# A change to a kernel

A Trainium2 kernel in raw Bass. Each change is traced through the code before it is run; then its result is given, and at the end why.

## The inputs

The reference program's inputs, by name, type and shape:

~~~text
L0_attn_x: float32 [8, 256, 128]
L0_attn_Wz: float32 [128, 128]
L0_attn_bz: float32 [128]
L0_attn_Wh: float32 [128, 128]
L0_attn_bh: float32 [128]
L0_ffn_Wqkv: float32 [6, 128, 3072]
L0_ffn_q_scale: float32 [6, 64]
L0_ffn_k_scale: float32 [6, 64]
L0_ffn_Wo: float32 [6, 1024, 128]
L0_ffn_ln_g: float32 [6, 128]
L0_ffn_ln_b: float32 [6, 128]
L0_ffn_W1: float32 [6, 128, 682]
L0_ffn_b1: float32 [6, 682]
L0_ffn_W2: float32 [6, 341, 128]
L0_ffn_b2: float32 [6, 128]
L1_attn_Wqa: float32 [128, 64]
L1_attn_Wqb: float32 [64, 128]
L1_attn_Wkva: float32 [128, 32]
L1_attn_Wkvb: float32 [32, 64]
L1_attn_Wout: float32 [128, 128]
L1_attn_bout: float32 [128]
L1_ffn_W1: float32 [8, 128, 512]
L1_ffn_b1: float32 [8, 512]
L1_ffn_W2: float32 [8, 512, 128]
L1_ffn_b2: float32 [8, 128]
L1_ffn_Wg: float32 [128, 8]
L1_ffn_bg: float32 [8]
~~~

## The kernel

This version passes the check below. Parts that the changes do not touch are left out, as marked.

~~~python
import math
from contextlib import ExitStack
import numpy as np
import concourse.bass as bass
from concourse import mybir
from concourse.bass import ds
F32 = mybir.dt.float32
BF16 = mybir.dt.bfloat16
I32 = mybir.dt.int32
U32 = mybir.dt.uint32
ALU = mybir.AluOpType
ACT = mybir.ActivationFunctionType
AX = mybir.AxisListType
P = 128
D = 128
NB, SEQ = 8, 256
NT = SEQ // P
DEPTH = 6
# ... lines 19 to 32 left out
NE, DFF = 8, 512
EC = DFF // P
TILES = NB * NT
NSLOT = 2
ROWN = D + 4
# ... lines 38 to 61 left out
class Signal:
    def __init__(self, sem, per=1, credit=0):
        self.sem, self.per, self.credit = sem, per, credit
    def after(self, n, k=None):
        return (n + self.credit) * self.per + (self.per if k is None else k) if self.per > 1 else n + self.credit + 1
    def start(self, eng):
        if self.credit:
            eng.sem_inc(self.sem, self.credit * self.per)
def steps(eng, count, lag):
    for s in range(lag):
        yield s, (lambda d, s=s: s >= d)
# ... lines 73 to 75 left out
        yield s, (lambda d, s=s: s - d < count)
def mixed_kernel(nc, A, out):
    with ExitStack() as ctx:
        def sb(name, shape, dt=F32):
            return ctx.enter_context(nc.sbuf_tensor(name, shape, dt))
        def sig(name, per=1, credit=0):
            return Signal(ctx.enter_context(nc.semaphore(name)), per, credit)
        bank = [ctx.enter_context(nc.psum_tensor(f"bank{i}", [P, 512], F32)) for i in range(8)]
        const = sb("const", [P, CONST_N])
        def cst(name):
            a, b = CONST_COLS[name]
            return const[:, a:b] if b <= CONST_N else late_const[:, a - CONST_N:b - CONST_N]
        ident = cst("ident")
# ... lines 89 to 93 left out
        xT = sb("xT", [P, NB * SEQ])
        uT = sb("uT", [P, NB * SEQ])
        lns = sb("lns", [P, SEQ])
# ... lines 97 to 135 left out
        w2 = sb("w2", [P, FC, D])
        lngb = sb("lngb", [P, 2])
        b1c = sb("b1c", [P, 2, FC])
        b2c = sb("b2c", [P, 1])
        gs = sb("gs", [P, FC, SEQ])
# ... lines 141 to 147 stand in the diff
        conesb = sb("conesb", [P, GRP, 32])
        cnb = sb("cnb", [P, KVH, GRP])
        late = kBD[:, :, :, :, :].rearrange("p h q e k -> p (h q e k)")
        ckm = late[:, 0:2048].rearrange("p (j k) -> p j k", j=2 * GRP)
        ct = late[:, 2048:3072].rearrange("p (m k) -> p m k", m=2)
        cq = late[:, 3072:3584]
# ... lines 154 to 156 left out
        late = attT[:, :, :].rearrange("p c k -> p (c k)")
        con, crd = late[:, 0:SEQ], late[:, SEQ:2 * SEQ]
# ... lines 159 to 166 left out
        dix, dixf = sb("dix", [P, NT, 8], U32), sb("dixf", [P, NSLOT, NT])
        ddiff, dexp, dden = sb("ddiff", [P, NT]), sb("dexp", [P, NT]), sb("dden", [P, NT])
        dwT = xn1[0:NE, :]
        late_const = kr[:, :, :, :].rearrange("p u h d -> p (u h d)")[:, 0:LATE_N]
        wA = sb("wA", [P, NB * NT, NE])
        acc = sb("acc", [P, NB * SEQ])
        late = vBD[:, :, :, :, :, :].rearrange("p h w e q d -> p (h w e q d)")
        we = late.rearrange("p (e m f) -> p e m f", e=NE, m=2)
        b1e = sb("b1e", [P, NE, EC])
        late = kBD[:, :, :, :, :].rearrange("p h q e k -> p (h q e k)")
# ... lines 177 to 182 left out
        late = ob[:, :, :, :].rearrange("p m h d -> p (m h d)")
        b1buf = [late[:, EC * k:EC * (k + 1)] for k in range(3)]
        ybase = late[:, 16:16 + NBUF]
        yidx = ybase.bitcast(U32)
# ... lines 187 to 193 stand in the diff
        count = late[:, 224:224 + NE]
        xg = [x[:, :, :, :].rearrange("p m h d -> p (m h d)")[:, 0:NSLOT * NT * ROWN].rearrange("p (m t c) -> p m t c", m=NSLOT, t=NT)
              for x in (t1, t2)]
        xnG = uT[:, 0:SEQ]
        gst, gmv, gve, gy = wst[:, 0:NT, :], wmv[:, 0:NT, :], wve[:, 0:NT], wy[:, 0:NT]
        late = pr[:, :, :, :].rearrange("p m h d -> p (m h d)")
        over = late[:, 256:256 + NE * TILES].rearrange("p (e k) -> p e k", e=NE)
        ntile = late[:, 384:384 + NE]
# ... lines 202 to 218 left out
        ln_in = sig("ln_in", credit=1)
        ln_t1 = sig("ln_t1", credit=1)
        ln_tok = sig("ln_tok", credit=1)
        ln_stats = sig("ln_stats", credit=1)
# ... lines 223 to 253 left out
        add_u = sig("add_u")
        cswap = sig("cswap")
        lat_mm, lat_ev, c_pq, c_pk, c_pv = (sig(x, credit=2) for x in ("lat_mm", "lat_ev", "c_pq", "c_pk", "c_pv"))
        c_mq, c_mk, c_cq, c_ck, cv_ev, c_cv = (sig(x, credit=2) for x in ("c_mq", "c_mk", "c_cq", "c_ck", "cv_ev", "c_cv"))
        c_ckm = sig("c_ckm", per=2)
        c_s, c_max, c_exp, c_pt = (sig(x, credit=12) for x in ("c_s", "c_max", "c_exp", "c_pt"))
        c_pta, c_ptd = sig("c_pta", credit=6), sig("c_ptd", credit=6)
        c_vz, c_one = sig("c_vz"), sig("c_one")
# ... lines 262 to 268 stand in the diff
        d_ln, d_ch, d_tab = sig("d_ln", per=LN_STEPS), sig("d_ch", per=GATE_STEPS, credit=1), sig("d_tab")
        g_rs, g_back, g_out = sig("g_rs", per=2), sig("g_back"), sig("g_out")
        xg_set, xg_sent = sig("xg_set", per=2), sig("xg_sent", per=16 * NSLOT * NT)
# ... lines 272 to 290 left out
        LN_C = DEPTH * NB
        def hold(eng):
            eng.sem_inc(held.sem, 1)
# ... lines 294 to 313 left out
        def wide_rsqrt(pool, w):
            pool.wait_ge(w_mv.sem, w_mv.after(w))
            pool.tensor_scalar(wve[:, :], wmv[:, :, 1], EPS, 1.0, ALU.add, ALU.mult).then_inc(w_rs.sem, 1)
# ... lines 317 to 326 left out
        def ln_turn_in(pe, i, src, dst):
            pe.wait_ge(ln_in.sem, ln_in.after(i))
            pe.wait_ge(ln_tok.sem, ln_tok.after(i - 1))
            for t in range(NT):
                mm = pe.transpose(dst[:, t * P:(t + 1) * P], src[:, t * P:(t + 1) * P], ident)
            mm.then_inc(ln_t1.sem, 1)
        def ln_keep(act, i, src, dst):
            act.wait_ge(ln_t1.sem, ln_t1.after(i))
            act.wait_ge(ln_stats.sem, ln_stats.after(i - 1))
            act.activation(dst, src, ACT.Copy).then_inc(ln_tok.sem, 1)
        def ln_turn_out(pe, i, dst):
            pe.wait_ge(ln_stats.sem, ln_stats.after(i))
# ... lines 339 to 342 left out
        def ln_moments(dve, i, src):
            dve.wait_ge(ln_tok.sem, ln_tok.after(i))
# ... lines 345 to 353 left out
        def ln_rsqrt(pool, i):
            pool.wait_ge(ln_mv.sem, ln_mv.after(i))
            pool.wait_ge(ln_stats.sem, ln_stats.after(i - 1))
            hold(pool)
            pool.tensor_scalar(lnve[:, :], lnmv[:, :, 1], EPS, 1.0, ALU.add, ALU.mult).then_inc(ln_ve.sem, 1)
            pool.wait_ge(ln_ve.sem, ln_ve.after(i))
            pool.tensor_tensor(lny[:, :], lnve[:, :], mhalf[:, 0:NT], ALU.pow).then_inc(ln_rs.sem, 1)
        def ln_normalise(dve, i, src):
# ... lines 362 to 366 left out
            ins.then_inc(ln_stats.sem, 1)
        def ln_negate(pool, i):
            pool.wait_ge(ln_rs.sem, ln_rs.after(i))
            hold(pool)
            pool.tensor_scalar(lnve[:, :], lnmv[:, :, 0], -1.0, 0.0, ALU.mult, ALU.add).then_inc(ln_ng.sem, 1)
            pool.wait_ge(ln_ng.sem, ln_ng.after(i, 1))
            pool.tensor_tensor(lnnb[:, :], lnve[:, :], lny[:, :], ALU.mult).then_inc(ln_ng.sem, 1)
        def ln_scale(act, i):
# ... lines 375 to 377 left out
            ins.then_inc(ln_stats.sem, 1)
        def seq_cols(b, n=SEQ, off=0):
            return ds(b * SEQ + off, n) if not isinstance(b, int) else slice(b * SEQ + off, b * SEQ + off + n)
        def shifted_copy(pool, dst, b, part, n):
            h = D // 2
            pool.tensor_copy(dst[:, 1:SEQ], uT[:, seq_cols(b, SEQ - 1)]).then_inc(part.sem, 1)
# ... lines 384 to 447 left out
        def layers_pe(pe):
            pe.matmul(bank[5][:, :], ident, cst("rot"), start=True, stop=True).then_inc(s_set.sem, 1)
# ... lines 450 to 628 left out
        def norms(dve, i):
# ... lines 630 to 632 left out
            def link(ins):
                nonlocal k
                k += 1
                ins.then_inc(nr.sem, 1)
                if k < NR_STEPS:
                    dve.wait_ge(nr.sem, nr.after(i, k))
# ... lines 639 to 646 left out
        def layers_dve(dve):
            for i, j, live, has, unit in units(dve):
# ... lines 649 to 665 left out
                if has(F_P):
                    _, slot, n = unit(F_P)
                    par = slot % 2
# ... lines 669 to 672 left out
                if j == UPB and live(2):
                    m = i - 2
                    for c in range(FC):
                        dve.wait_ge(g_act.sem, g_act.after(m, c + 1))
                        dve.scalar_tensor_tensor(out=hT[0:FSZ[c], c, :], in0=up[c][0:FSZ[c], 0:SEQ],
                                                 scalar=b1c[0:FSZ[c], 0, c:c + 1], in1=gs[0:FSZ[c], c, :],
                                                 op0=ALU.add, op1=ALU.mult).then_inc(h_mul.sem, 1)
# ... lines 680 to 686 left out
                if has(F_P):
                    _, slot, n = unit(F_P)
                    par = slot % 2
                    dve.wait_ge(o_mm.sem, o_mm.after(n))
                    dve.wait_ge(p_inv.sem, p_inv.after(n))
                    dve.tensor_tensor(ob[:, par], bank[7][:, :].rearrange("p (h d) -> p h d", h=HH),
                                      rinv[:, par, :].unsqueeze(2).broadcast_to([P, HH, DH]), ALU.mult).then_inc(o_norm.sem, 1)
                if has(F_Q):
                    _, slot, n = unit(F_Q)
                    dve.wait_ge(sq_half.sem, sq_half.after(n))
                    dve.tensor_reduce(ss[:, slot, :], sqh[:, :, :], AX.X, ALU.add).then_inc(ss_red.sem, 1)
# ... lines 698 to 710 left out
        def turn_tables(pool, i):
            pool.wait_ge(ld_rot.sem, ld_rot.after(i >> 3))
            pool.wait_ge(k_mul.sem, k_mul.after(UPB * i - 1))
            for t in range(NT):
                ins = pool.tensor_tensor(rot[:, t], rot_base[:, t], qks[:, :, :], ALU.mult)
            ins.then_inc(tabs.sem, 1)
        def layers_pool(pool):
# ... lines 718 to 721 left out
            for i, j, live, has, unit in units(pool):
# ... lines 723 to 725 left out
                if j == UPB and live(-1):
                    pool.wait_ge(v_mm.sem, v_mm.after(UPB * i + UPB - 1))
                    pool.wait_ge(f_res.sem, f_res.after(i + 1 - NB))
                    hold(pool)
                    shifted_copy(pool, xs, (i + 1) & 7, xs_part, i + 1).then_inc(xs_in.sem, 1)
                if has(F_T):
                    it, slot, n = unit(F_T)
                    pool.wait_ge(nr.sem, nr.after(it))
                    for r, add, norm, half in ((qr, q_add, q_norm, 0), (kr, k_add, k_norm, 1)):
                        x = r[:, slot].rearrange("p (h d) -> p h d", d=DH) if half == 0 else r[:, slot]
                        pool.wait_ge(add.sem, add.after(n))
                        pool.tensor_tensor(x, x, rn[:, slot, half * HH:(half + 1) * HH].unsqueeze(2).broadcast_to([P, HH, DH]),
                                           ALU.mult).then_inc(norm.sem, 1)
                if j == 1 and live(2):
                    m = i - 2
                    pool.wait_ge(u_res.sem, u_res.after(2 * m + 1))
                    pool.wait_ge(ln_t1.sem, ln_t1.after(m - 1))
                    hold(pool)
                    shifted_copy(pool, lns, m & 7, ln_part, m).then_inc(ln_in.sem, 1)
# ... lines 745 to 767 left out
        def load_rot(sp, layer):
            half = DH // 2
            sp.wait_ge(tabs.sem, tabs.after(layer * NB - 1))
            hold(sp)
            for m, name in ((0, "L0_ffn_q_scale"), (2, "L0_ffn_k_scale")):
                v = load_row(layer, name)
                sp.dma_start(qks[:, m, :], v.broadcast_to([P, DH])).then_inc(ld_rot.sem, 16)
                sp.dma_start(qks[:, m + 1, 0:half], v[:, half:DH].broadcast_to([P, half])).then_inc(ld_rot.sem, 16)
                sp.dma_start(qks[:, m + 1, half:DH], v[:, 0:half].broadcast_to([P, half])).then_inc(ld_rot.sem, 16)
        def load_qkv(sp, layer, h):
            sp.wait_ge(v_mm.sem, v_mm.after((layer * NB - 1) * UPB + 2 * h + 1))
# ... lines 779 to 782 left out
        def load_wo(sp, layer, h):
            sp.wait_ge(y_mm.sem, y_mm.after((layer * NB - 1) * 2 + h))
# ... lines 785 to 787 left out
        def load_up(sp, layer):
            sp.wait_ge(h_mul.sem, h_mul.after(layer * NB - 1))
# ... lines 790 to 799 left out
        def load_down(sp, layer):
            sp.wait_ge(f_res.sem, f_res.after(layer * NB - 1))
# ... lines 802 to 808 left out
        def blank_rows(sp, part):
            n = NROWS // P // BLANKS
            dst = rows.rearrange("(r p) c -> p r c", p=P)[:, part * n:(part + 1) * n, :]
            sp.dma_start(dst, blank.unsqueeze(1).broadcast_to([P, n, ROWN])).then_inc(ld_late.sem, 16)
# ... lines 813 to 848 left out
        def layers_sp(sp):
# ... lines 850 to 853 left out
            with sp.Fori(0, DEPTH - 1) as layer:
                layer_sp(sp, layer, False)
            layer_sp(sp, DEPTH - 1, True)
        def tail_loads(sp):
            def load(dst, src, **how):
                sp.dma_start(dst, src, **how).then_inc(ld_tail.sem, 16)
            load(wqa[:, :], A["L1_attn_Wqa"])
            load(wqb[:, 0, :], A["L1_attn_Wqb"])
# ... lines 862 to 868 stand in the diff
            load(bgb[:, :], A["L1_ffn_bg"].rearrange("(o e) -> o e", o=1).broadcast_to([P, NE]))
        def swap_weights(dve):
            dve.wait_ge(ld_tail.sem, 16 * TAIL_LOADS)
            dve.tensor_copy(wvb[:, :].rearrange("k (r d) -> k r d", r=KVH), wkvn[:, :, :, 1])
            dve.tensor_copy(wkb[:, 0, :].rearrange("k (r j d) -> k r j d", r=KVH, j=GRP),
                            wkvn[:, :, :, 0].unsqueeze(2).broadcast_to([KVL, KVH, GRP, QD])).then_inc(cswap.sem, 1)
# ... lines 875 to 879 left out
        def xcols(t):
            return xT[:, t * P:(t + 1) * P]
# ... lines 882 to 930 left out
        def gru_dve(dve):
# ... lines 932 to 936 left out
            for g in range(NGR):
                dve.wait_ge(x_turned.sem, g + 1)
                dve.tensor_copy(xT[:, g * GW:(g + 1) * GW], bank[g][:, :]).then_inc(x_kept.sem, 1)
            dve.wait_ge(x_kept.sem, NGR)
            dve.wait_ge(ld_gru.sem, 16 * 4)
            def scan(g):
# ... lines 943 to 945 left out
                dve.tensor_scalar(za, zs, -1.0, 1.0, ALU.mult, ALU.add).then_inc(gru_a.sem, 1)
                dve.scalar_tensor_tensor(out=zb, in0=bank[2 * (g % 2) + 1][:, :], scalar=bzh[:, 1:2], in1=zs,
                                         op0=ALU.add, op1=ALU.mult).then_inc(gru_b.sem, 1)
# ... lines 949 to 970 left out
            wide_normalise(dve, 1, xtok, wnorm)
        QUADS = ((0, 0, GRP, 1), (1, 0, 2, 2), (1, 2, 2, 2))
# ... lines 973 to 1002 stand in the diff
        def gate_normalise(dve, c, p, again):
            dve.wait_ge(g_rs.sem, g_rs.after(c))
            if again:
                dve.wait_ge(xg_sent.sem, xg_sent.after(c - 2))
            for t in range(NT):
                ins = dve.tensor_scalar(xg[p][:, 0, t, 0:D], tokens(c)[:, t, :], gmv[:, t, 0:1], gy[:, t:t + 1],
                                        ALU.subtract, ALU.mult)
            ins.then_inc(d_ln.sem, 1)
# ... lines 1011 to 1021 stand in the diff
            for t in range(NT):
                mm = pe.transpose(bank[2][:, t * P:(t + 1) * P], xg[p][:, 0, t, 0:D], ident)
            mm.then_inc(g_back.sem, 1)
        def choose_logits(pe, g):
            pe.wait_ge(g_out.sem, g_out.after(g))
            pe.wait_ge(d_ch.sem, d_ch.after(g - 1, PLACE))
            for t in range(NT):
                mm = pe.matmul(bank[3][:, t * NE:(t + 1) * NE], xnG[:, t * P:(t + 1) * P], wg[:, :], start=True, stop=True)
# ... lines 1030 to 1043 stand in the diff
        def choose_bias(dve, g):
            dve.wait_ge(d_lmm.sem, d_lmm.after(g))
            link(dve, dve.tensor_tensor(dlg[:, :, :], bank[3][:, 0:NT * NE].rearrange("p (t e) -> p t e", t=NT),
                                        bgb[:, :].unsqueeze(1).broadcast_to([P, NT, NE]), ALU.add), g, LOGIT)
# ... lines 1048 to 1085 stand in the diff
                    pool.indirect_dma_start(rows[:, :], bass.IndirectOffsetOnAxis(ap=slot_u[p][:, k:k + 1], axis=0),
                                            xg[p][:, m, t, :], None).then_inc(xg_sent.sem, 16)
        def lat_pe(pe):
            low, high = bank[0][:, 0:SEQ], bank[0][:, SEQ:2 * SEQ]
# ... lines 1090 to 1106 left out
            def turns(a, m, g):
                for r in range(KVH):
                    G = NG * a + KVH * m + r
# ... lines 1110 to 1119 stand in the diff
                        mm = pe.transpose(bank[2 + r % 2][:, q * P:(q + 1) * P], cp[:, r, q * P:(q + 1) * P], ident)
                    mm.then_inc(c_pt.sem, 1)
            def values(a, m):
                t, j0, nh, nk = QUADS[m]
                n = NQ * a + m
                pe.wait_ge(c_pta.sem, c_pta.after(2 * n + 1))
                pe.wait_ge(c_ptd.sem, c_ptd.after(2 * n + 1))
# ... lines 1127 to 1129 left out
                for x in range(4):
                    j, kb = j0 + x // nk, x % nk
                    for o, ones in ((0, False), (SEQ, True)):
                        for r in range(KVH):
                            mm = pe.matmul(bank[1][32 * r:32 * r + 32, o + t * P:o + (t + 1) * P],
                                           conesb[:, j, :] if ones else cvj[:, kb, r, j, :], cpT[r][:, x * P:(x + 1) * P],
                                           start=(m == 0 and x == 0 and not ones), stop=(x == 3), skip_group_check=True)
                mm.then_inc(c_o.sem, 1)
            pe.wait_ge(ld_tail.sem, 16 * TAIL_LOADS)
# ... lines 1139 to 1168 stand in the diff
                            if live(0):
                                pe.wait_ge(ln_tok.sem, ln_tok.after(LN_C + s))
                            for t in range(NT):
                                mm = pe.matmul(high[:, t * 32:(t + 1) * 32], ckva[:, t * P:(t + 1) * P], wvb[:, :], start=True, stop=True)
                            mm.then_inc(c_pv.sem, 1)
                    if m == 1:
                        if live(0):
                            if live(1):
                                pe.wait_ge(cv_ev.sem, cv_ev.after(a))
                            ln_turn_out(pe, LN_C + s, high)
                        if live(1):
                            values(a, 0)
                        if live(2):
                            pe.wait_ge(c_nrm.sem, c_nrm.after(c))
                            if live(0):
                                pe.wait_ge(ln_out.sem, ln_out.after(LN_C + s))
                            elif live(1):
# ... lines 1186 to 1193 stand in the diff
                            pe.wait_ge(lat_ev.sem, lat_ev.after(s))
                            for x in range(2):
                                mm = pe.matmul(bank[0][:, x * SEQ:(x + 1) * SEQ], wkb[:, x, :], ckva[:, :], start=True, stop=True)
# ... lines 1197 to 1206 left out
                    if m == 1 and live(0):
                        pe.wait_ge(ln_out.sem, ln_out.after(LN_C + s))
                        if live(2):
                            pe.wait_ge(c_res.sem, c_res.after(c))
                        pe.matmul(low[0:QL, :], wqa[:, :], xnT[:, :], start=True, stop=True)
# ... lines 1212 to 1218 stand in the diff
                    if m == 0 and live(3):
                        act.wait_ge(g_back.sem, g_back.after(s - 3))
                        act.wait_ge(d_lmm.sem, d_lmm.after(s - 4))
# ... lines 1222 to 1228 left out
                    for r in range(KVH):
# ... lines 1230 to 1240 left out
                        if r == 0 and m == 1 and live(0):
                            act.wait_ge(ln_t2.sem, ln_t2.after(LN_C + s))
                            act.wait_ge(lat_mm.sem, lat_mm.after(s - 1))
                            act.activation(xnT[:, :], bank[0][:, SEQ:2 * SEQ], ACT.Copy).then_inc(ln_out.sem, 1)
                    if m == 2 and live(3):
                        act.wait_ge(d_ch.sem, d_ch.after(s - 3, DIFF))
                        act.activation(dexp[:, :], ddiff[:, :], ACT.Exp).then_inc(d_e.sem, 1)
                    if live(1):
# ... lines 1249 to 1253 left out
                        for r in (0, 2):
                            act.wait_ge(c_pt.sem, c_pt.after(NG * a + KVH * m + r))
# ... lines 1256 to 1271 stand in the diff
                        ln_normalise(dve, LN_C + s, tokens(s))
                    if live(1):
                        for r in range(KVH):
                            G = NG * a + KVH * m + r
# ... lines 1276 to 1281 stand in the diff
                        if live(2):
                            dve.wait_ge(c_o.sem, c_o.after(NQ * c + 2))
                            dve.reciprocal(crd, bank[1][:, SEQ:2 * SEQ]).then_inc(c_nrm.sem, 1)
                            dve.wait_ge(c_nrm.sem, c_nrm.after(c, 1))
# ... lines 1286 to 1293 stand in the diff
                    if m == 2 and live(0):
# ... lines 1295 to 1300 stand in the diff
                    if live(1):
# ... lines 1302 to 1313 stand in the diff
            pool.memset(conesb[:, :, :], 0.0).then_inc(c_one.sem, 1)
            pool.wait_ge(c_one.sem, 1)
# ... lines 1316 to 1318 left out
            pool.wait_ge(add_u.sem, 1)
# ... lines 1320 to 1322 left out
            def prepare(s, par):
                def mask_keys(k0):
                    pool.tensor_tensor(ckm[:, par * GRP:(par + 1) * GRP, k0:k0 + P], ck[:, k0:k0 + P].unsqueeze(1).broadcast_to([P, GRP, P]),
                                       cst("rowmask").unsqueeze(2).broadcast_to([P, GRP, P]), ALU.mult).then_inc(c_ckm.sem, 1)
# ... lines 1327 to 1331 left out
                pool.wait_ge(c_mq.sem, c_mq.after(s))
                pool.tensor_tensor(cq[:, par * SEQ:(par + 1) * SEQ], ct[:, 0, 0:SEQ], ct[:, 0, SEQ:], ALU.add).then_inc(c_cq.sem, 1)
                mask_keys(P)
            def values(s):
                pool.wait_ge(cv_ev.sem, cv_ev.after(s))
                hold(pool)
# ... lines 1338 to 1347 stand in the diff
                if live(2):
                    gate_rsqrt(pool, s - 2)
                if live(0):
                    prepare(s, par)
# ... lines 1352 to 1358 stand in the diff
                    mm = pe.transpose(bank[4 + g][0:NE, t * P:(t + 1) * P], wA[:, g * TG + t, :], ident)
                mm.then_inc(d_wT.sem, 1)
# ... lines 1361 to 1372 left out
        def gate_dve(dve):
            k = 0
            def step(ins):
                nonlocal k
                k += 1
# ... lines 1378 to 1384 stand in the diff
            step(dve.tensor_tensor_scan(tend, cst("ones")[:, 0:NE], ntile, 0.0, ALU.mult, ALU.add))
            tile = cst("tile").unsqueeze(2).broadcast_to([P, NTL, NE])
            step(dve.tensor_tensor(past, tile, tend.unsqueeze(1).broadcast_to([P, NTL, NE]), ALU.is_ge))
            step(dve.tensor_reduce(tex, past, AX.X, ALU.add))
            step(dve.tensor_tensor(past, past, ntile.unsqueeze(1).broadcast_to([P, NTL, NE]), ALU.mult))
            step(dve.tensor_reduce(tst, past, AX.X, ALU.add))
            step(dve.tensor_tensor(tst, cst("tile"), tst, ALU.subtract))
# ... lines 1392 to 1400 left out
        def sorted_sp(sp):
            sp.wait_ge(d_tab.sem, TABLE)
            sp.wait_ge(xg_sent.sem, xg_sent.after(NB - 1))
            for i in range(NTL):
# ... lines 1405 to 1408 left out
                sp.dma_start(rowbuf[i % NBUF], rows[ds(row, P), :]).then_inc(e_row[i % NBUF].sem, 16)
# ... lines 1410 to 1422 left out
        def sorted_pe(pe):
            pe.wait_ge(d_acc.sem, d_acc.after(NGR - 1))
            for i in range(NTL + 2):
                if i < NTL:
# ... lines 1427 to 1429 left out
                    pe.transpose(bank[i % 2][:, 0:P], rowbuf[i % NBUF][:, 0:D], ident).then_inc(e_turn.sem, 1)
# ... lines 1431 to 1449 left out
        def sorted_act(act):
            act.preload_act_table(ACT.Gelu)
            for i in range(NTL + 1):
# ... lines 1453 to 1461 left out
                if i:
# ... lines 1463 to 1466 left out
                    act.activation(ybuf[n % NBUF], bank[4 + n % 2][:, 0:P], ACT.Identity,
                                   scale=rowbuf[n % NBUF][:, D + 2:D + 3]).then_inc(e_y.sem, 1)
        def sorted_dve(dve):
            dve.wait_ge(ld_exp.sem, 16 * (NE + 1))
            for i in range(NTL):
# ... lines 1472 to 1474 left out
                dve.tensor_copy(wbuf[i % 3], we[:, ds(e, 1), :, :].rearrange("p e m f -> p (e m f)")).then_inc(e_w.sem, 1)
                if i >= 3:
                    dve.wait_ge(e_gelu.sem, i - 2)
                dve.tensor_copy(b1buf[i % 3], b1e[:, ds(e, 1), :].rearrange("p e c -> p (e c)")).then_inc(e_w.sem, 1)
# ... lines 1479 to 1486 left out
                dve.scalar_tensor_tensor(out=yidx[:, i % NBUF:i % NBUF + 1], in0=r[:, D + 1:D + 2], scalar=float(i),
                                         in1=r[:, D:D + 1], op0=ALU.mult, op1=ALU.add).then_inc(e_idx.sem, 1)
# ... lines 1489 to 1504 left out
        def _(sp):
            for x in credited["sp"]:
                x.start(sp)
            sp.dma_start(const[:, :], A["const"][:, 0:CONST_N]).then_inc(ld_const.sem, 16)
            sp.dma_start(xtok[:, :, :], A["L0_attn_x"].rearrange("b (t p) d -> p (b t) d", p=P)).then_inc(ld_x.sem, 16)
            for m, (w, b) in enumerate((("L0_attn_Wz", "L0_attn_bz"), ("L0_attn_Wh", "L0_attn_bh"))):
                sp.dma_start(wzh[:, m, :], A[w]).then_inc(ld_gru.sem, 16)
                sp.dma_start(bzh[:, m:m + 1], A[b].rearrange("(p o) -> p o", o=1), allow_slow_non_contiguous=True).then_inc(ld_gru.sem, 16)
            tail_loads(sp)
            layers_sp(sp)
            sp.wait_ge(y_mm.sem, y_mm.after(DEPTH * NB * 2 - 1))
            sp.dma_start(late_const, A["const"][:, CONST_N:]).then_inc(ld_late.sem, 16)
            sp.dma_start(we[:, :, 0, :], A["L1_ffn_W1"].rearrange("e p f -> p e f")).then_inc(ld_exp.sem, 16)
            for e in range(NE):
                sp.dma_start(we[:, e, 1, :].rearrange("p (c d) -> p c d", c=EC),
                             A["L1_ffn_W2"][e].rearrange("(c p) d -> p c d", p=P)).then_inc(ld_exp.sem, 16)
            sorted_sp(sp)
        @block.gpsimd
        def _(pool):
# ... lines 1524 to 1531 left out
            pool.tensor_copy(causal[:, :, :], cst("causal").rearrange("p (t q) -> p t q", t=NT)).then_inc(cast_done.sem, 1)
            pool.tensor_copy(identb[:, :], ident).then_inc(cast_done.sem, 1)
# ... lines 1534 to 1613 left out
    put("region", np.tile(np.repeat(np.arange(NE, dtype=f32) * (REGION * P), NT), (P, 1)))
    put("same", np.tile((np.arange(NT) > 0).astype(f32), (P, NE)))
# ... lines 1616 to 1626 left out
def kernel(**inputs):
# ... lines 1628 to 1632 left out
    A = {}
    for name, a in arrays.items():
        A[name] = nc.dram_tensor(f"in_{name}_dram", a.shape, mybir.dt.from_np(a.dtype), kind="ExternalInput").ap()
# ... lines 1636 to 1639 left out
~~~

## The check

Each version is built for the chip and then run in the instruction-level simulator with its race detector on. The run must end, and the outputs must be finite and agree with the reference within bounds. A version can fail by a data race, a semaphore race, a deadlock, NaN or inf, wrong values, a read of memory that it has not written, or a refusal by the build. The simulator fills memory that was never written with NaN and refuses most reads of bytes that still belong to an earlier tile.

## Change 1, to the kernel above

~~~diff
--- before.py
+++ after.py
@@ -141,7 +141,7 @@
         hT = sb("hT", [P, FC, SEQ])
         wqa, wqb, wkva = sb("wqa", [P, QL]), sb("wqb", [QL, 2, P]), sb("wkva", [P, KVL])
         wkvn, wkb, wvb = sb("wkvn", [KVL, KVH, QD, 2]), sb("wkb", [KVL, 2, P]), sb("wvb", [KVL, KVH * QD])
-        wout, boutr = sb("wout", [P, D]), sb("boutr", [1, D])
+        wout, boutb = sb("wout", [P, D]), sb("boutb", [P, D])
         cqa, ckva = sb("cqa", [QL, SEQ]), sb("ckva", [KVL, SEQ])
         ck = sb("ck", [P, SEQ])
         cvn = sb("cvn", [P, NT, KVH, QD])
@@ -187,7 +187,8 @@
         oh = late[:, 32:64].rearrange("p (m t e) -> p m t e", m=NSLOT, t=NT)
         spot = late[:, 64:96].rearrange("p (m t e) -> p m t e", m=NSLOT, t=NT)
         dwx = late[:, 96:128].rearrange("p (m t e) -> p m t e", m=NSLOT, t=NT)
-        member, run, cum, place, total = (late[:, 128 + 16 * k:144 + 16 * k] for k in range(5))
+        member, run, cum, place = (late[:, 128 + 16 * k:144 + 16 * k] for k in range(4))
+        member_run = late[:, 128:160]
         slot = late[:, 208:212].rearrange("p (m t) -> p m t", m=NSLOT)
         dpx = late[:, 212:216].rearrange("p (m t) -> p m t", m=NSLOT)
         slot_u = [late[:, 216 + 4 * k:220 + 4 * k].bitcast(U32) for k in range(2)]
@@ -262,7 +263,7 @@
         c_o = sig("c_o")
         c_nrm = sig("c_nrm", per=2, credit=2)
         c_y, c_res = sig("c_y"), sig("c_res", credit=3)
-        LN_STEPS, LOGIT, DIFF, MEMBER, PLACE, RUN, ROW_SET, GATE_STEPS = 3, 1, 3, 7, 9, 10, 17, 19
+        LN_STEPS, LOGIT, ROWS, ROW_SET, ROWS_END, DIFF, MEMBER, PLACE, GATE_STEPS = 3, 1, 1, 9, 12, 14, 18, 20, 20
         TABLE = 12
         ld_late = sig("ld_late")
         d_lmm, d_e, d_count = sig("d_lmm", credit=1), sig("d_e"), sig("d_count")
@@ -862,7 +863,7 @@
             load(wkva[:, :], A["L1_attn_Wkva"])
             load(wkvn[:, :, :, :], A["L1_attn_Wkvb"].rearrange("k (r d m) -> k r d m", r=KVH, d=QD))
             load(wout[:, :], A["L1_attn_Wout"])
-            load(boutr[:, :], A["L1_attn_bout"].rearrange("(o d) -> o d", o=1))
+            load(boutb[:, :], A["L1_attn_bout"].rearrange("(o d) -> o d", o=1).broadcast_to([P, D]))
             load(b1e[:, :, :].rearrange("p e c -> p (e c)"), A["L1_ffn_b1"].rearrange("e (c p) -> p (e c)", p=P), allow_slow_non_contiguous=True)
             load(b2e[:, :], A["L1_ffn_b2"])
             load(wg[:, :], A["L1_ffn_Wg"])
@@ -973,30 +974,22 @@
         NQ = len(QUADS)
         NG = NQ * KVH
         C_LAG = 4
-        def pairs(eng):
-            for s in range(C_LAG):
-                yield s, s % 2, (lambda d, s=s: s >= d)
-            with eng.Fori(C_LAG // 2, NB // 2) as h:
-                for u in range(2):
-                    yield 2 * h + u, u, (lambda d: True)
-            for s in range(NB, NB + C_LAG):
-                yield s, s % 2, (lambda d, s=s: s - d < NB)
+        def pairs():
+            for s in range(NB + C_LAG):
+                yield s, s % 2, (lambda d, s=s: 0 <= s - d < NB)
         def tokens(s):
             return acc[:, seq_cols(s)].rearrange("p (t d) -> p t d", t=NT)
         def gate_moments(dve, c):
             dve.wait_ge(c_res.sem, c_res.after(c))
-            hold(dve)
             for t in range(NT):
                 ins = dve.bn_stats(gst[:, t, :], tokens(c)[:, t, :])
             ins.then_inc(d_ln.sem, 1)
             dve.wait_ge(d_ln.sem, d_ln.after(c, 1))
-            hold(dve)
             for t in range(NT):
                 ins = dve.bn_aggr(gmv[:, t, :], gst[:, t, :])
             ins.then_inc(d_ln.sem, 1)
         def gate_rsqrt(pool, c):
             pool.wait_ge(d_ln.sem, d_ln.after(c, 2))
-            hold(pool)
             pool.tensor_scalar(gve, gmv[:, :, 1], EPS, 1.0, ALU.add, ALU.mult).then_inc(g_rs.sem, 1)
             pool.wait_ge(g_rs.sem, g_rs.after(c, 1))
             pool.tensor_tensor(gy, gve, mhalf[:, 0:NT], ALU.pow).then_inc(g_rs.sem, 1)
@@ -1011,11 +1004,9 @@
         def twin_rows(pool, c, p, again):
             if again:
                 pool.wait_ge(xg_sent.sem, xg_sent.after(c - 2))
-                hold(pool)
             pool.tensor_copy(xg[p][:, :, :, D:D + 2],
                              cst("dest").rearrange("p (m t c) -> p m t c", m=NSLOT, t=TILES)[:, :, ds(c * NT, NT), :]).then_inc(xg_set.sem, 1)
             pool.wait_ge(d_ln.sem, d_ln.after(c))
-            hold(pool)
             pool.tensor_copy(xg[p][:, 1, :, 0:D], xg[p][:, 0, :, 0:D]).then_inc(xg_set.sem, 1)
         def choose_turn(pe, g, p):
             pe.wait_ge(d_ln.sem, d_ln.after(g))
@@ -1030,14 +1021,9 @@
             mm.then_inc(d_lmm.sem, 1)
         def choose_counts(pe, g):
             pe.wait_ge(d_ch.sem, d_ch.after(g, MEMBER))
-            pe.wait_ge(d_ch.sem, d_ch.after(g - 1, RUN))
             w = NE * NT
-            pe.matmul(bank[3][:, 0:w], ident, cst("region"), start=True, stop=False)
-            for t in range(NT):
-                earlier = run.rearrange("p (e t) -> p e t", e=NE)[:, :, t].unsqueeze(2).broadcast_to([P, NE, NT])
-                pe.matmul(bank[3][:, 0:w], cst("ones"), earlier, start=False, stop=False)
-            pe.matmul(bank[3][:, 0:w], cst("later"), member, start=False, stop=True)
-            pe.matmul(bank[3][:, w:2 * w], cst("ones"), member, start=True, stop=True).then_inc(d_count.sem, 1)
+            pe.matmul(bank[3][:, 0:2 * w], cst("ones"), member_run, start=True, stop=False)
+            pe.matmul(bank[3][:, w:2 * w], cst("later"), member, start=False, stop=True).then_inc(d_count.sem, 1)
         def link(dve, ins, g, k):
             ins.then_inc(d_ch.sem, 1)
             dve.wait_ge(d_ch.sem, d_ch.after(g, k))
@@ -1048,38 +1034,39 @@
         def choose_member(dve, g):
             for t in range(NT):
                 ins = dve.max(dmx[:, t, :], dlg[:, t, :])
-            link(dve, ins, g, 2)
+            link(dve, ins, g, ROWS_END + 1)
             link(dve, dve.tensor_tensor(ddiff[:, :], dmx[:, :, 1], dmx[:, :, 0], ALU.subtract), g, DIFF)
-            hold(dve)
             for t in range(NT):
                 ins = dve.max_index(dix[:, t, :], dmx[:, t, :], dlg[:, t, :])
-            link(dve, ins, g, 4)
-            link(dve, dve.tensor_copy(dixf[:, :, :].rearrange("p m t -> p t m"), dix[:, :, 0:NSLOT]), g, 5)
+            link(dve, ins, g, DIFF + 1)
+            link(dve, dve.tensor_copy(dixf[:, :, :].rearrange("p m t -> p t m"), dix[:, :, 0:NSLOT]), g, DIFF + 2)
             link(dve, dve.tensor_tensor(oh, cst("iota").unsqueeze(1).unsqueeze(1).broadcast_to([P, NSLOT, NT, NE]),
-                                        dixf[:, :, :].unsqueeze(3).broadcast_to([P, NSLOT, NT, NE]), ALU.is_equal), g, 6)
+                                        dixf[:, :, :].unsqueeze(3).broadcast_to([P, NSLOT, NT, NE]), ALU.is_equal), g, DIFF + 3)
             link(dve, dve.tensor_tensor(member.rearrange("p (e t) -> p t e", e=NE), oh[:, 0], oh[:, 1], ALU.add), g, MEMBER)
         def choose_place(dve, g):
             w = NE * NT
             dve.wait_ge(d_count.sem, d_count.after(g))
-            link(dve, dve.tensor_tensor_scan(cum, cst("same"), bank[3][:, w:2 * w], 0.0, ALU.mult, ALU.add), g, 8)
-            link(dve, dve.tensor_tensor(place, bank[3][:, 0:w], cum, ALU.add), g, PLACE)
+            link(dve, dve.tensor_tensor_scan(cum, cst("same"), bank[3][:, 0:w], 0.0, ALU.mult, ALU.add), g, MEMBER + 1)
+            link(dve, dve.tensor_tensor(place, bank[3][:, w:2 * w], cum, ALU.add), g, PLACE)
         def choose_rows(dve, g, p):
-            link(dve, dve.tensor_tensor(run, run, member, ALU.add), g, RUN)
+            k = g + 1
             link(dve, dve.tensor_tensor(spot, oh, place.rearrange("p (e t) -> p t e", e=NE).unsqueeze(1).broadcast_to([P, NSLOT, NT, NE]),
-                                        ALU.mult), g, 11)
-            link(dve, dve.tensor_reduce(slot, spot, AX.X, ALU.add), g, 12)
-            link(dve, dve.tensor_copy(slot_u[p], slot.rearrange("p m t -> p (m t)")), g, 13)
+                                        ALU.mult), k, ROWS + 1)
+            link(dve, dve.tensor_reduce(slot, spot, AX.X, ALU.add), k, ROWS + 2)
+            link(dve, dve.tensor_copy(slot_u[p], slot.rearrange("p m t -> p (m t)")), k, ROWS + 3)
             dve.wait_ge(d_e.sem, d_e.after(g))
-            link(dve, dve.tensor_scalar(dden[:, :], dexp[:, :], 1.0, None, ALU.add), g, 14)
-            link(dve, dve.reciprocal(dpx[:, 0, :], dden[:, :]), g, 15)
-            link(dve, dve.tensor_tensor(dpx[:, 1, :], dexp[:, :], dpx[:, 0, :], ALU.mult), g, 16)
-            link(dve, dve.tensor_copy(xg[p][:, :, :, D + 2], dpx), g, ROW_SET)
-            link(dve, dve.tensor_tensor(dwx, oh, dpx.unsqueeze(3).broadcast_to([P, NSLOT, NT, NE]), ALU.mult), g, 18)
-            link(dve, dve.tensor_tensor(wA[:, ds(g * NT, NT), :], dwx[:, 0], dwx[:, 1], ALU.add), g, GATE_STEPS)
+            link(dve, dve.tensor_scalar(dden[:, :], dexp[:, :], 1.0, None, ALU.add), k, ROWS + 4)
+            link(dve, dve.reciprocal(dpx[:, 0, :], dden[:, :]), k, ROWS + 5)
+            link(dve, dve.tensor_tensor(dpx[:, 1, :], dexp[:, :], dpx[:, 0, :], ALU.mult), k, ROWS + 6)
+            link(dve, dve.tensor_tensor(dwx, oh, dpx.unsqueeze(3).broadcast_to([P, NSLOT, NT, NE]), ALU.mult), k, ROWS + 7)
+            link(dve, dve.tensor_copy(xg[p][:, :, :, D + 2], dpx), k, ROW_SET)
+            link(dve, dve.tensor_tensor(wA[:, ds(g * NT, NT), :], dwx[:, 0], dwx[:, 1], ALU.add), k, ROW_SET + 1)
+            link(dve, dve.tensor_tensor(run, run, member, ALU.add), k, ROW_SET + 2)
+            link(dve, dve.tensor_tensor(run.rearrange("p (e t) -> p e t", e=NE), run.rearrange("p (e t) -> p e t", e=NE),
+                                        member.rearrange("p (e t) -> p e t", e=NE)[:, :, ::-1], ALU.add), k, ROWS_END)
         def send_rows(pool, g, p):
             pool.wait_ge(xg_set.sem, xg_set.after(g))
-            pool.wait_ge(d_ch.sem, d_ch.after(g, ROW_SET))
-            hold(pool)
+            pool.wait_ge(d_ch.sem, d_ch.after(g + 1, ROW_SET))
             for m in range(NSLOT):
                 for t in range(NT):
                     k = m * NT + t
@@ -1110,10 +1097,10 @@
                     pe.wait_ge(c_exp.sem, c_exp.after(G))
                     if g is not None and (m, r) == (0, 0):
                         pe.wait_ge(g_out.sem, g_out.after(g))
+                    if g is not None and g >= 1 and (m, r) == (0, 1):
+                        pe.wait_ge(d_ch.sem, d_ch.after(g - 1, PLACE))
                     if g is not None and (m, r) == (1, 1):
                         pe.wait_ge(d_ch.sem, d_ch.after(g, LOGIT))
-                    if g is not None and (m, r) == (2, 1):
-                        pe.wait_ge(d_ch.sem, d_ch.after(g, PLACE))
                     ev, n = (c_pta, c_ptd)[r % 2], 2 * (NQ * a + m) + r // 2
                     pe.wait_ge(ev.sem, ev.after(n - 1))
                     for q in range(4):
@@ -1139,30 +1126,32 @@
             pe.wait_ge(cast_done.sem, 2)
             pe.wait_ge(cswap.sem, 2)
             pe.wait_ge(c_one.sem, 2)
-            pe.wait_ge(add_u.sem, 1)
             pe.wait_ge(ld_late.sem, 16 * (BLANKS + 1))
-            for s, par, live in pairs(pe):
+            for s, par, live in pairs():
                 a, c = s - 1, s - 2
                 for m in range(NQ):
                     if live(1):
                         scores(a, 1 - par, m)
-                    if live(3):
-                        if m == 0:
-                            n = NQ * (s - 2) + 2 if live(2) else NQ * NB - 1
+                    if m == 0 and live(4):
+                        n = NQ * c + 2 if live(2) else NQ * NB - 1
+                        pe.wait_ge(c_ptd.sem, c_ptd.after(2 * n + 1))
+                        choose_counts(pe, s - 4)
+                    if m == 1 and live(3):
+                        n = NQ * a if live(1) else NQ * NB - 1
+                        pe.wait_ge(c_ptd.sem, c_ptd.after(2 * n + 1))
+                        choose_logits(pe, s - 3)
+                    if m == 0:
+                        if live(0):
+                            pe.wait_ge(add_u.sem, add_u.after(s))
+                            pe.wait_ge(c_mq.sem, c_mq.after(s - 1))
+                            pe.wait_ge(ln_tok.sem, ln_tok.after(LN_C + s - 1))
+                            for t in range(NT):
+                                mm = pe.transpose(low[:, t * P:(t + 1) * P], xcols(s * NT + t), ident)
+                            mm.then_inc(ln_t1.sem, 1)
+                        if live(3):
+                            n = NQ * c + 2 if live(2) else NQ * NB - 1
                             pe.wait_ge(c_pta.sem, c_pta.after(2 * n + 1))
                             choose_turn(pe, s - 3, 1 - par)
-                        if m == 1:
-                            n = NQ * a if live(1) else NQ * NB - 1
-                            pe.wait_ge(c_ptd.sem, c_ptd.after(2 * n + 1))
-                            choose_logits(pe, s - 3)
-                        if m == 2:
-                            n = NQ * a + 1 if live(1) else NQ * NB - 1
-                            pe.wait_ge(c_ptd.sem, c_ptd.after(2 * n + 1))
-                            choose_counts(pe, s - 3)
-                    if m == 0:
-                        if live(0):
-                            pe.wait_ge(c_mq.sem, c_mq.after(s - 1))
-                            ln_turn_in(pe, LN_C + s, lns, low)
                         if live(2):
                             values(c, 2)
                         if live(1):
@@ -1186,8 +1175,7 @@
                                 pe.wait_ge(cv_ev.sem, cv_ev.after(a))
                             for t in range(NT):
                                 y = low[:, t * P:(t + 1) * P]
-                                pe.matmul(y, cst("ones")[0:1, :], boutr[:, :], start=True, stop=False)
-                                mm = pe.matmul(y, con[:, t * P:(t + 1) * P], wout[:, :], start=False, stop=True)
+                                mm = pe.matmul(y, con[:, t * P:(t + 1) * P], wout[:, :], start=True, stop=True)
                             mm.then_inc(c_y.sem, 1)
                     if m == 2:
                         if live(0):
@@ -1212,7 +1200,7 @@
                         pe.matmul(high[0:KVL, :], wkva[:, :], xnT[:, :], start=True, stop=True).then_inc(lat_mm.sem, 1)
         def lat_act(act):
             act.preload_act_table(ACT.Exp)
-            for s, par, live in pairs(act):
+            for s, par, live in pairs():
                 a = s - 1
                 for m in range(NQ):
                     t, j0, nh, nk = QUADS[m]
@@ -1256,16 +1244,15 @@
                             act.activation(cpT[r], bank[2][:, :], ACT.Copy).then_inc(c_pta.sem, 1)
         def lat_dve(dve):
             dve.wait_ge(f_res.sem, f_res.after(DEPTH * NB - 1))
-            dve.tensor_tensor(xT[:, :], xT[:, :], uT[:, :], ALU.add).then_inc(add_u.sem, 1)
-            dve.wait_ge(add_u.sem, 1)
+            def add_stream(b):
+                x = xT[:, seq_cols(b)]
+                dve.tensor_tensor(x, x, uT[:, seq_cols(b)], ALU.add).then_inc(add_u.sem, 1)
+            add_stream(0)
             dve.wait_ge(ld_tail.sem, 16 * TAIL_LOADS)
             dve.wait_ge(ld_late.sem, 16 * (BLANKS + 1))
-            dve.memset(run, 0.0)
-            for s, par, live in pairs(dve):
+            dve.tensor_scalar(run, cst("region"), ident[:, 0:1], None, ALU.mult)
+            for s, par, live in pairs():
                 a, c = s - 1, s - 2
-                if live(0):
-                    dve.wait_ge(ln_t1.sem, ln_t1.after(LN_C + s - 1))
-                    dve.tensor_copy(lns[:, :], xT[:, seq_cols(s)]).then_inc(ln_in.sem, 1)
                 for m in range(NQ):
                     t, j0, nh, nk = QUADS[m]
                     if m == 1 and live(0):
@@ -1276,6 +1263,10 @@
                             dve.wait_ge(c_s.sem, c_s.after(G))
                             dve.tensor_reduce(cnb[:, r, 0:nh], bank[4 + r][:, :].rearrange("p (h k) -> p h k", h=nh), AX.X,
                                               ALU.max, negate=True).then_inc(c_max.sem, 1)
+                            if m == 0 and r == 1 and live(4):
+                                choose_place(dve, s - 4)
+                    elif m == 0 and live(4):
+                        choose_place(dve, s - 4)
                     if m == 0:
                         if live(0):
                             ln_moments(dve, LN_C + s, tokens(s))
@@ -1286,8 +1277,12 @@
                             dve.tensor_tensor(con, bank[1][:, 0:SEQ], crd, ALU.mult).then_inc(c_nrm.sem, 1)
                     if m == 1 and live(3):
                         choose_bias(dve, s - 3)
-                    if m == 2 and live(3):
-                        choose_place(dve, s - 3)
+                    elif m == 1 and live(4):
+                        dve.sem_inc(d_ch.sem, LOGIT)
+                    if m == 1 and live(4):
+                        choose_rows(dve, s - 4, par)
+                    elif m == 1 and live(3):
+                        dve.sem_inc(d_ch.sem, ROWS_END - ROWS)
                     if m == 1 and live(2):
                         dve.wait_ge(c_y.sem, c_y.after(c))
                         dve.tensor_tensor(acc[:, seq_cols(c)], bank[0][:, 0:SEQ], acc[:, seq_cols(c)], ALU.add).then_inc(c_res.sem, 1)
@@ -1295,6 +1290,9 @@
                         dve.wait_ge(c_pk.sem, c_pk.after(s))
                         dve.wait_ge(c_ck.sem, c_ck.after(s - 1))
                         dve.tensor_tensor(ct[:, 1, :], bank[0][:, :], rope, ALU.mult).then_inc(c_mk.sem, 1)
+                    if m == 2 and live(3):
+                        choose_member(dve, s - 3)
+                    if m == 2 and live(0):
                         dve.wait_ge(c_pq.sem, c_pq.after(s))
                         dve.wait_ge(c_cq.sem, c_cq.after(s - 1))
                         dve.tensor_tensor(ct[:, 0, :], bank[0][:, :], rope, ALU.mult).then_inc(c_mq.sem, 1)
@@ -1302,12 +1300,12 @@
                         for r in (1, 3):
                             dve.wait_ge(c_pt.sem, c_pt.after(NG * a + KVH * m + r))
                             dve.tensor_copy(cpT[r], bank[3][:, :]).then_inc(c_ptd.sem, 1)
+                            if m == 0 and r == 1 and live(-1):
+                                add_stream(s + 1)
+                    elif m == 0 and live(-1):
+                        add_stream(s + 1)
                     if m == 1 and live(2):
                         gate_moments(dve, c)
-                    if m == 1 and live(3):
-                        choose_member(dve, s - 3)
-                    if m == 2 and live(3):
-                        choose_rows(dve, s - 3, 1 - par)
                     if m == 2 and live(2):
                         gate_normalise(dve, c, par, live(4))
         def lat_pool(pool):
@@ -1338,10 +1336,13 @@
                 for j in range(GRP):
                     ins = pool.tensor_copy(cvj[:, :, :, j, j * QD:(j + 1) * QD], cvn[:, :, :, :])
                 ins.then_inc(c_cv.sem, 1)
-            for s, par, live in pairs(pool):
+            for s, par, live in pairs():
                 if live(0):
                     ln_rsqrt(pool, LN_C + s)
                 if live(1):
+                    pool.wait_ge(ln_stats.sem, ln_stats.after(LN_C + s - 1))
+                    x = tokens(s - 1)
+                    pool.tensor_tensor(x, x, boutb[:, :].unsqueeze(1).broadcast_to([P, NT, D]), ALU.add)
                     values(s - 1)
                 if live(4):
                     send_rows(pool, s - 4, par)
@@ -1352,7 +1353,7 @@
                 if live(2):
                     twin_rows(pool, s - 2, par, live(4))
         def gate_pe(pe):
-            pe.wait_ge(d_ch.sem, d_ch.after(NB - 1))
+            pe.wait_ge(d_ch.sem, d_ch.after(NB, ROWS_END))
             pe.matmul(bank[3][:, 0:NE * NT], cst("ones"), run, start=True, stop=True).then_inc(d_count.sem, 1)
             for g in range(NGR):
                 for t in range(TG):
@@ -1378,7 +1379,8 @@
                 ins.then_inc(d_tab.sem, 1)
                 dve.wait_ge(d_tab.sem, k)
             dve.wait_ge(d_count.sem, d_count.after(NB))
-            step(dve.tensor_reduce(count, bank[3][:, 0:NE * NT].rearrange("p (e t) -> p e t", e=NE), AX.X, ALU.add))
+            step(dve.tensor_tensor(count, bank[3][:, 0:NE * NT].rearrange("p (e t) -> p e t", e=NE)[:, :, 0],
+                                   cst("region").rearrange("p (e t) -> p e t", e=NE)[:, :, 0], ALU.subtract))
             step(dve.tensor_tensor(over, count.unsqueeze(2).broadcast_to([P, NE, TILES]),
                                    cst("fill").unsqueeze(1).broadcast_to([P, NE, TILES]), ALU.is_gt))
             step(dve.tensor_reduce(ntile, over, AX.X, ALU.add))
~~~

### Trace

1. The diff, in order.
- `boutr [1,D]` becomes `boutb [P,D]`.
- `total` goes; `member_run = late[:,128:160]` covers `member` and `run`.
- The `d_ch` step numbers change, with GATE_STEPS 20.
- The `boutb` load is a broadcast.
- `pairs` is unrolled, and several `hold` calls go.
- `choose_counts` shrinks to two matmuls in bank 3.
- `choose_member`, `choose_place` and `choose_rows` are renumbered. Rows and place move one iteration later.
- The `turns` waits move from (2,1) to (0,1).
- PE transposes `xT` directly and `lns` is skipped; the bias matmul goes.
- `add_u` becomes one increment per stream.
- `run` starts from `region`; Pool adds the bias into `acc`.
- `gate_pe` waits on a new value, and `count` subtracts `region`.

2. Space and the load of `boutb`. A `[1,128]` F32 tile already reserves 512 B on all partitions, so `[P,128]` costs the same. The load has the form of `bgb`'s and the count of tail loads is unchanged. Does Pool read `boutb` before it lands? At s=1 Pool waits `ln_stats.after(LN_C + 0)`. DVE raises that inside its loop, after `dve.wait_ge(ld_tail.sem, 16 * TAIL_LOADS)`. Closed through DVE.

3. The `d_ch` numbers, window g.
- Bias is 1.
- `choose_rows(g-1)` with k=g: spot 2, slot 3, slot_u 4, dden 5, reciprocal 6, product 7, dwx 8, row set 9, wA 10, run 11, reversed add 12 = ROWS_END.
- `choose_member(g)`: max 13, diff 14 = DIFF, max_index 15, dixf 16, oh 17, member 18 = MEMBER.
- Place: 19 and 20 = PLACE.

At s=3 the bias brings 20+1=21, `sem_inc(ROWS_END - ROWS)` adds 11 for 32, and member ends at 38. At s=4, m=0, place ends at 40, bias gives 41, and rows(0) wait for `after(1,k)` = 42 to 52. At s=11, place(7) ends at 180, `sem_inc(LOGIT)` gives 181, and rows(7) end at 192. `d_ch.after(NB, ROWS_END)` = 9*20+12 = 192. Every number matches.

4. Can a bare `dve.sem_inc` be counted early by some wait? At s=3 it follows the bias `link`, which waits for its own increment; at s=11 it follows the `link` of PLACE. So no DVE increment of `d_ch` is outstanding. The values it passes, 22 to 32, have no foreign waiter: `send_rows` waits from `after(1,9)` = 49 up. Closed.

5. Bank 3. `choose_counts(s-4)` at m=0 waits `c_ptd.after(2*n+1)` with n = NQ*c+2, the last quad of the previous stream, so DVE has read that turn. MEMBER(s-4) comes after its bias read. The turn r=1 of m=0 writes bank 3 too: `g >= 1 and (m, r) == (0, 1)` waits for PLACE(g-1), which is place(s-4). Logits wait for `d_ch.after(g - 1, PLACE)`; g=0 gives 20, the credit. The turn at (1,1) waits for LOGIT. At (2,1) nothing new lies in bank 3, so the dropped wait is not missed. For s=9 to 11 there are no turns and n is NQ*NB-1. Closed.

6. The arithmetic of the counts. w=16. The first matmul writes ones@member into 0:16 and ones@run into 16:32; the second adds later@member to 16:32, where the first has just set the bits, so it accumulates. `run` starts as `region` times column 0 of the identity, so only partition 0 holds it and ones@run returns region once. Each trip adds `member[e,t]` and then, with `[:, :, ::-1]`, `member[e,1-t]`, so both t columns hold the sum over t. That replaces the old two-matmul sum. `link` waits between the in-place adds. The columns 0:16 see no stop=True of their own. The Trainium skill says `last_mm` has no observable effect and the start has cleared the bank, so the values are right; how the check tracks groups is not visible.

7. Who overwrites `member`, `run`, `oh` too soon? `choose_rows(s-4)` runs at m=1, `choose_member(s-3)` at m=2. PE's read ended with `d_count`, awaited in `choose_place` at m=0. MEMBER(g) follows the `run` update for g-1, so PE reads complete sums. `ddiff` is rewritten only after `d_e.after(g)` in rows. Closed.

8. `xg` parity: g=s-4 has parity `par`, as passed. `gate_normalise` for s-2 reuses `xg[par]` at m=2 after `xg_sent.after(c - 2)`. Pool's `send_rows(s-4)` waits ROW_SET from DVE's m=1. Could this cycle? Pool's work before it is `ln_rsqrt(s)`, the bias add behind `ln_stats.after(LN_C + s - 1)` and values(s-1); DVE needs `ln_rsqrt(s)` before m=1 but neither `gate_rsqrt(s-2)` nor `prepare(s)`, which come later. `gate_moments` and `gate_normalise` follow ROW_SET. `slot_u[p]` was freed by the same `xg_sent` wait two iterations earlier. No cycle.

9. DVE now waits in m=0, r=1 for `d_count(s-4)`. PE issues the counts after `scores(a, …, 0)`, whose four results DVE needs anyway, and the counts need MEMBER from the previous iteration. ACT's wait for DIFF at m=2 now depends on DVE passing `c_pk(s)`, hence on `lat_ev(s)`. The ACT line that raises `lat_ev` is left out; it must run for s=0, where `if live(1)` is false. Nothing printed puts it behind the DIFF wait, so no cycle is shown.

10. `add_u`: `add_stream(0)` gives 1. Iteration s adds s+1 for s=0 (the `elif`) through s=6 (r==1), eight in all. PE waits `add_u.after(s)` = s+1. DVE reaches stream s in iteration s-1, before PE needs it. `xnG` aliases `uT[:,0:256]`, first written at s=3, long after `add_stream(0)`. Pool still waits `add_u >= 1`, now covering stream 0 only; the writes after it are left out. The moved transpose keeps the waits on `c_mq(s-1)` and `ln_tok`, and bank 0 low is free.

11. Pool's bias add has no increment. Writers and readers of `acc` stream s-1: ACT's keep (`ln_tok`), DVE moments and normalise, ended by `ln_stats.after(LN_C + s - 1)`, which Pool awaits. The next access is DVE's residual at s+1 after `c_y`. The add stands before `values(s-1)`, whose last copy raises `c_cv`. The Trainium skill says a Pool instruction completes when all eight cores are done and each core takes its share in turn, so that increment covers the add. The PE wait on `c_cv` is in left-out lines; `cvj` is its operand for those outputs, so `c_o`, `c_nrm`, `c_y` follow. LayerNorm sees the value before the bias, as before.

12. The tail: `count` is bank 3 column t=0 minus `region`, one PSUM and one SBUF operand, still one `d_tab` step, so TABLE = 12 holds. `d_count.after(NB)` = 9 matches eight counts plus `gate_pe`.

13. The removed `hold` calls raise only `held`; no printed line waits on it, and every real wait beside them stays.

14. No fault found. The riskiest new access is Pool's unsignalled write of `acc`, closed by the `c_cv` increment behind it and the `ln_stats` wait before it. What remains open is `lat_ev`'s place, Pool's writes behind `add_u >= 1` and the group check. The forecast is a pass.

Verdict before the run: it passes the check (chance of passing: 75 in 100).

### Result

The version passed the check.

## Why change 1 passed

A near version deadlocked:

~~~text
DeadlockException: Deadlock detected!
simulate(): machine quiescent with 11 timeline(s) still parked — deadlock:
  The program has branches, so an instruction said to be still to come may never run.
  Core 0: PL is stuck at I-2369 (EventSemaphore, just before kernel.py:1073): xg_set (Sem227) is 14 and must be >= 16. Everything found on this core that adds to it has run; PL I-2353 (TensorCopy, kernel.py:1010) is the last in program order.
[cut]
~~~

From that version to this one:

~~~diff
--- before.py
+++ after.py
@@ -1005,5 +1005,5 @@
             if again:
                 pool.wait_ge(xg_sent.sem, xg_sent.after(c - 2))
-                pool.tensor_copy(xg[p][:, :, :, D:D + 2],
+            pool.tensor_copy(xg[p][:, :, :, D:D + 2],
                              cst("dest").rearrange("p (m t c) -> p m t c", m=NSLOT, t=TILES)[:, :, ds(c * NT, NT), :]).then_inc(xg_set.sem, 1)
             pool.wait_ge(d_ln.sem, d_ln.after(c))
~~~

The fragile place is the removal of `hold(pool)` from the body of `if again:` in `twin_rows`. The next statement, the `cst("dest")` copy into `xg[p][:, :, :, D:D + 2]`, must stay outside that `if`, because it gives one of the two `xg_set` increments each stream needs (`per=2`).

In the near version the copy stands under the `if`. `again` is `live(4)` with c = s-2, so it is false for c = 0 and 1. Increments are then 1+1 for those streams and 2 for each of the six others: 14, the value in the message. `send_rows` for stream 7 waits for `xg_set.after(7)` = 7*2+2 = 16. The earlier waits all pass: by stream 6 the count is 14 against a need of 14. Only the last stops, and the message says everything that adds to `xg_set` on that core has run.

In this version the copy runs for all eight streams, 16 in all. It also writes columns D and D+1 for streams 0 and 1. The rule, from the code, is that an increment counted per stream must not depend on a condition that guards only a reuse wait.

The rest holds as counted: `d_ch` ends at 192 = `after(NB, ROWS_END)`, and DVE brings `add_u` to s+1, the value PE waits for at stream s, in its iteration s-1 (for stream 0, ahead of the loop).

On a chip. No chip run of this version is shown, and a pass in the simulator leaves that open.

The trace in hindsight. The forecast was right. Step 3 decided most of it: its `d_ch` values, 21, 32, 38, 40, 52, 181 and 192, recount correctly, and step 5 closes bank 3. The trace never counted `xg_set`, the semaphore the near version broke; step 8 covers parity, `xg_sent` and the ROW_SET order, and step 13 says that the removed `hold` calls raise only `held` and that the real waits stay. The run settles the doubts of step 14 for the simulator and build: no cycle through `lat_ev`, no race behind `add_u >= 1`, no refusal over accumulation groups. Steps 9, 10 and 11 rested on left-out lines for `lat_ev`, Pool's later writes and the PE wait on `c_cv`.

To carry over. When a line is removed from the body of a Python `if` that guards only a reuse wait, check that the following copy and its `then_inc` still run on every trip, and count the increments against the last wait, since earlier waits may all pass.
